# A change to a kernel

A Trainium2 kernel in raw Bass. Each change is traced through the code before it is run; then its result is given, and at the end why.

## The inputs

The reference program's inputs, by name, type and shape:

~~~text
x: float32 [1, 128, 128]
ctx_1024: float32 [1, 2048, 128]
mask_Bx1x1xS2_if1: int32 [1, 1, 1, 2048]
L0_xattn_w_sim: float32 [384]
L0_xattn_b_sim: float32 [1]
L0_xattn_W_qv: float32 [512, 128]
L0_xattn_b_qv: float32 [128]
L0_attn_Wq: float32 [128, 128]
L0_attn_bq: float32 [128]
L0_attn_Wk: float32 [128, 128]
L0_attn_bk: float32 [128]
L0_attn_Wv: float32 [128, 128]
L0_attn_bv: float32 [128]
L0_attn_Wo: float32 [128, 128]
L0_attn_bo: float32 [128]
L0_ffn_q_w: float32 [128, 128]
L0_ffn_q_b: float32 [128]
L0_ffn_k_w: float32 [128, 64]
L0_ffn_k_b: float32 [64]
L0_ffn_v_w: float32 [128, 64]
L0_ffn_v_b: float32 [64]
L0_ffn_o_w: float32 [128, 128]
L0_ffn_o_b: float32 [128]
L0_ffn_router_w: float32 [128, 8]
L0_ffn_router_b: float32 [8]
L0_ffn_w1: float32 [8, 128, 256]
L0_ffn_b1: float32 [8, 256]
L0_ffn_w2: float32 [8, 256, 128]
L0_ffn_b2: float32 [8, 128]
L1_xattn_Wq: float32 [128, 128]
L1_xattn_bq: float32 [128]
L1_xattn_Wk: float32 [128, 128]
L1_xattn_bk: float32 [128]
L1_xattn_Wv: float32 [128, 128]
L1_xattn_bv: float32 [128]
L1_xattn_Wo: float32 [128, 128]
L1_xattn_bo: float32 [128]
L1_attn_qkv_weight: float32 [384, 128]
L1_attn_proj_weight: float32 [128, 128]
L1_attn_proj_bias: float32 [128]
L1_ffn_q_nw: float32 [255, 128]
L1_ffn_q_nb: float32 [255]
L1_ffn_q_w1: float32 [256, 128, 16]
L1_ffn_q_b1: float32 [256, 16]
L1_ffn_q_w2: float32 [256, 16, 128]
L1_ffn_q_b2: float32 [256, 128]
L1_ffn_k_nw: float32 [255, 128]
L1_ffn_k_nb: float32 [255]
L1_ffn_k_w1: float32 [256, 128, 16]
L1_ffn_k_b1: float32 [256, 16]
L1_ffn_k_w2: float32 [256, 16, 128]
L1_ffn_k_b2: float32 [256, 128]
L1_ffn_v_nw: float32 [255, 128]
L1_ffn_v_nb: float32 [255]
L1_ffn_v_w1: float32 [256, 128, 16]
L1_ffn_v_b1: float32 [256, 16]
L1_ffn_v_w2: float32 [256, 16, 128]
L1_ffn_v_b2: float32 [256, 128]
L1_ffn_f_nw: float32 [255, 128]
L1_ffn_f_nb: float32 [255]
L1_ffn_f_w1: float32 [256, 128, 16]
L1_ffn_f_b1: float32 [256, 16]
L1_ffn_f_w2: float32 [256, 16, 128]
L1_ffn_f_b2: float32 [256, 128]
L2_xattn_W_q: float32 [128, 128]
L2_xattn_W_k: float32 [128, 128]
L2_xattn_W_v: float32 [128, 128]
L2_xattn_W_o: float32 [128, 128]
L2_xattn_b_o: float32 [128]
L2_attn_Wqkv: float32 [384, 128]
L2_attn_Wout: float32 [128, 128]
L2_attn_Wpos: float32 [16, 4]
L2_attn_coeffs: float32 [4, 101]
L2_ffn_ln1_scale: float32 [128]
L2_ffn_ln1_bias: float32 [128]
L2_ffn_w_qkv: float32 [128, 384]
L2_ffn_b_qkv: float32 [384]
L2_ffn_w_attnproj: float32 [128, 128]
L2_ffn_b_attnproj: float32 [128]
L2_ffn_ln2_scale: float32 [128]
L2_ffn_ln2_bias: float32 [128]
L2_ffn_w_gate: float32 [128, 8]
L2_ffn_b_gate: float32 [8]
L2_ffn_w_fc: float32 [8, 128, 512]
L2_ffn_b_fc: float32 [8, 512]
L2_ffn_w_fcproj: float32 [8, 512, 128]
L2_ffn_b_fcproj: float32 [8, 128]
L3_xattn_w_kv: float32 [128, 2048]
L3_xattn_w_q: float32 [128, 1024]
L3_xattn_w_out1: float32 [1024, 128]
L3_xattn_w_out2: float32 [128, 128]
L3_xattn_gamma: float32 [128]
L3_attn_Wq: float32 [128, 128]
L3_attn_Wk: float32 [128, 128]
L3_attn_Wv: float32 [128, 128]
L3_attn_Wm1: float32 [32, 128]
L3_attn_bm1: float32 [32]
L3_attn_Wm2: float32 [16, 32]
L3_attn_bm2: float32 [16]
L3_attn_Wproj: float32 [128, 128]
L3_attn_Wfc: float32 [512, 128]
L3_attn_Wcp: float32 [128, 512]
L3_ffn_conf_w: float32 [8, 128]
L3_ffn_conf_b: float32 [8]
L3_ffn_gate_w: float32 [8, 512, 128]
L3_ffn_up_w: float32 [8, 512, 128]
L3_ffn_down_w: float32 [8, 128, 512]
L3_ffn_wealth: float32 [8]
~~~

## The kernel

This version passes the check below. Parts that the changes do not touch are left out, as marked.

~~~python
from contextlib import ExitStack
import numpy as np
import concourse.bass as bass
from concourse import mybir
F32 = mybir.dt.float32
BF16 = mybir.dt.bfloat16
F32R = mybir.dt.float32r
I32 = mybir.dt.int32
ALU = mybir.AluOpType
ACT = mybir.ActivationFunctionType
AX = mybir.AxisListType
P = 128
# ... lines 13 to 47 left out
PACKS = {"first": FIRST, "const": CONST, "cols": COLS, "w_a": W_A, "w_l0f": W_L0F, "w_b": W_B, "w_c": W_C, "w_l2f": W_L2F, "w_l3f": W_L3F, "w_l3d": W_L3D}
STAGES = ("l0x", "l0a", "l0f", "l1x", "l1a", "l1f", "l2x", "l2a", "l2f", "l3x", "l3a", "l3f")
DEBUG = False
def width(pack):
    return sum(n for _, n in pack)
class Steps:
    def __init__(self, sem):
        self.sem, self.order, self.value, self.taken = sem, [], {}, 0
# ... lines 56 to 60 left out
    def at(self, name):
        return self.value[name]
# ... lines 63 to 66 left out
def build(nc, dram, out, scratch, dbg=None):
    ctx = ExitStack()
    with ctx:
        def sb(name, shape, dt=F32):
            return ctx.enter_context(nc.sbuf_tensor(name, shape, dt))
        def sem(name):
            return ctx.enter_context(nc.semaphore(name))
        ps = ctx.enter_context(nc.psum_tensor("banks", [P, 8, BANK], F32))
        tiles = {n: sb("p_" + n, [P, width(PACKS[n])]) for n in ("first", "const", "cols", "w_a")}
        rows_t = sb("p_rows", [P, width(ROWS)])
        REG = 8192
        region_at = -(-nc.sbuf_base // 32) * 32
        region = sb("region", [P, 3 * REG])
        ctxT = sb("ctxT", [P, CTX])
        keysT = sb("keysT", [P, CTX])
        values_t = sb("values", [P, CTX + 32])
        probs = sb("probs", [P, 2, CTX])
        probsT = sb("probsT", [P, 4, BANK])
        xs = sb("xs", [P, 2, P])
        xb = sb("xb", [P, P])
        xn = sb("xn", [P, P])
        xnT = sb("xnT", [P, P])
        tA = sb("tA", [P, P])
        tB = sb("tB", [P, P])
        tC = sb("tC", [P, P])
        tD = sb("tD", [P, P])
        tE = sb("tE", [P, P])
        tF = sb("tF", [P, P])
        tG = sb("tG", [P, P])
        st = sb("st", [P, 6])
        mv = sb("mv", [P, 4])
        half = sb("half", [P, 2])
        one = sb("one", [P, P])
        identb = sb("identb", [P, P], BF16)
        leaf_at = sb("leaf_at", [P, 4])
        leaf_no = sb("leaf_no", [P, 4], mybir.dt.uint32)
        causalb = sb("causalb", [P, P], BF16)
        small = sb("small", [P, 64])
        small2 = sb("small2", [P, 64])
        small3 = sb("small3", [P, 64])
        small4 = sb("small4", [P, 64])
        seen = sb("seen", [P, 4])
        nmax = sb("nmax", [P, H])
        wsum = sb("wsum", [P, 2, H])
        vaug = sb("vaug", [P, H * 9 + 32])
        values = values_t[:, 0:CTX].rearrange("p (t n) -> p t n", n=P)
        shared = sb("shared", [P, 16 * P])
        nodew = shared[:, 0:4 * NODES]
        nbias = shared[:, 8 * P:8 * P + 4 * NODES]
        U = ps[:, 6, :]
        at = {}
        for n, pack in (*((n, PACKS[n]) for n in tiles), ("rows", ROWS)):
            base = rows_t if n == "rows" else tiles[n]
            o = 0
            for name, w in pack:
                at[name if n != "w_a" else "w_" + name] = base[:, o:o + w]
                o += w
        def inside(base, pack):
            o = base
            for name, w in PACKS[pack]:
                at[pack + "." + name] = region[:, o:o + w]
                o += w
            return o
        leaves = {n: region[:, o:o + LEAF] for n, o in (("q", 0), ("v", LEAF), ("k", 2 * REG), ("f", 0))}
        w_b_at = 2 * REG - width(W_B) - width(W_C)
        assert w_b_at >= max(2 * LEAF, REG)
        inside(2 * REG, "w_l0f")
        inside(0, "w_l2f")
        inside(inside(w_b_at, "w_b"), "w_c")
        inside(0, "w_l3f")
        inside(2 * REG, "w_l3d")
        sbq_at = -(-nc.sbuf_base // 32) * 32
        sbq = sb("sbq", [P, CTX])
        def over(name, shape, offset):
            return nc.alloc_sbuf_tensor_at(name, shape, F32R, offset=offset)
        keys_r = {"l1x": over("keys_l1x", [P, 4, CTX], region_at + 4 * REG),
                  "l2x": over("keys_l2x", [P, 4, CTX], region_at + 8 * REG)}
        query_r = over("query_r", [P, CTX], sbq_at)
        query_lo = over("query_lo", [P, CTX], region_at + 8 * REG)
        ctx_hi = over("ctx_hi", [P, CTX], region_at + 8 * REG + 4 * CTX)
        ctx_lo = over("ctx_lo", [P, CTX], region_at + 8 * REG + 8 * CTX)
# ... lines 148 to 153 stand in the diff
                 ("x", "first", "const", "cols", "rows", "w_a", "ctxT", "ctx", "mask", "w_l0f", "l0f_b2", "node",
                  "leaf_q", "leaf_k", "leaf_v", "leaf_f", "w_b", "w_c", "w_l2f", "l2f_b2", "w_l3f", "w_l3d", "ctx2", "bias", "keys_l1x", "keys_l2x")}
        load_n = {}
        stored = sem("stored")
        bias_out = sem("bias_stored")
        linked = {"v": 0, "a": 0, "g": 0}
        def vl(dve, ins):
            linked["v"] += 1
            ins.then_inc(v_link, 1)
            dve.wait_ge(v_link, linked["v"])
        def al(act, ins):
            linked["a"] += 1
            ins.then_inc(a_link, 1)
            act.wait_ge(a_link, linked["a"])
        def gl(pool, ins):
            linked["g"] += 1
            ins.then_inc(g_link, 1)
            pool.wait_ge(g_link, linked["g"])
        parts = {"pe": [], "dve": [], "act": [], "pool": [], "sp": []}
        def on(engine):
            def add(f):
                parts[engine].append(f)
                return f
            return add
        def mm(o, lhsT, rhs, start=True, stop=True):
            return nc.tensor.matmul(o, lhsT, rhs, start=start, stop=stop)
        def tr(o, i, n=P):
            return nc.tensor.transpose(o, i, ident[0:n, 0:n])
        def bc(ap, axis, shape):
            return ap.unsqueeze(axis).broadcast_to(shape)
        x_at = {n: i % 2 for i, n in enumerate(STAGES)}
        def stack_keys(sp, tag, high):
            sp.wait_ge(A.sem, A.at((tag, "k", 3)))
            sp.wait_ge(G.sem, G.at((tag, "low")))
            for t in range(4):
                for part in range(3 if tag == "l1x" else 4):
                    src = (high if part < 2 else keysT[:, :])[32 * t:32 * t + 32, :]
                    load("keys_" + tag, keys_r[tag][32 * part:32 * part + 32, t, :].bitcast(F32), src)
                if tag == "l1x":
                    if t:
                        load("keys_" + tag, keys_r[tag][96:97, t, :].bitcast(F32), keys_r[tag][96:97, 0, :].bitcast(F32))
                    load("keys_" + tag, keys_r[tag][97:128, t, :].bitcast(F32), keysT[1:32, :])
        def load(name, dst, src):
            load_n[name] = load_n.get(name, 0) + 16
            nc.sync.dma_start(dst, src).then_inc(loads[name], 16)
        def loaded(eng, name):
            eng.wait_ge(loads[name], {"node": 32, "keys_l1x": 19 * 16, "keys_l2x": 256}.get(name, 16))
        @on("sp")
        def _(sp):
            load("x", xs[:, 0, :], dram["x"])
            load("first", tiles["first"][:, :], dram["first"])
            load("mask", keysT[96:97, :].bitcast(I32), dram["mask"])
            load("cols", tiles["cols"][:, :], dram["cols"])
            load("ctxT", ctxT[:, :], dram["ctxT"])
            load("rows", rows_t[:, :], dram["rows"].partition_broadcast(P))
            load("ctx", values, dram["ctx"])
            load("w_a", tiles["w_a"][:, :], dram["w_a"])
            load("const", tiles["const"][:, :], dram["const"])
            load("w_l0f", region[:, 2 * REG:2 * REG + width(W_L0F)], dram["w_l0f"])
            load("l0f_b2", b2rows, dram["l0f_b2"].partition_broadcast(P))
            sp.wait_ge(V.sem, V.at("d.3"))
            nc.sync.dma_start(scratch, dists[:, :]).then_inc(bias_out, 16)
            stack_keys(sp, "l1x", shared[:, :])
            loaded(sp, "keys_l1x")
            load("node", nodew, dram["node"])
            load("node", nbias, dram["nbias"].partition_broadcast(P))
            sp.wait_ge(V.sem, V.at("l1x.o"))
            load("w_b", region[:, w_b_at:w_b_at + width(W_B)], dram["w_b"])
            load("w_c", region[:, w_b_at + width(W_B):2 * REG], dram["w_c"])
            sp.wait_ge(T.sem, T.at(("o", "k")))
            stack_keys(sp, "l2x", probsT[:, :, :].rearrange("p a b -> p (a b)"))
            sp.wait_ge(T.sem, T.at(("o", "f")))
            load("w_l2f", region[:, 0:REG], dram["w_l2f"])
            sp.wait_ge(bias_out, 16)
            sp.wait_ge(V.sem, V.at("l1f.x"))
            hankel = bass.AP(scratch.tensor, 0, [[1, P], [255, H], [1, P]])
            load("bias", biases.rearrange("p (h t) -> p h t", h=H), hankel)
            sp.wait_ge(V.sem, V.at("l2x.o"))
            load("ctx2", values[:, :, 0:P], dram["ctx"])
            load("l2f_b2", b2rows, dram["l2f_b2"].partition_broadcast(P))
            sp.wait_ge(V.sem, V.at("l2f.x"))
            load("w_l3f", region[:, 0:REG], dram["w_l3f"])
            sp.wait_ge(T.sem, T.at(("l3x", "w", H - 1)))
            load("w_l3d", region[:, 2 * REG:2 * REG + width(W_L3D)], dram["w_l3d"])
        def norm_plan(tag):
            V.plan(tag + ".var", tag + ".xn")
            G.plan(tag + ".rstd")
        def norm_vector(dve, tag, src, eps=EPS):
            vl(dve, nc.vector.bn_stats(st[:, :], src))
            vl(dve, nc.vector.bn_aggr(mv[:, 0:2], st[:, :]))
            nc.vector.tensor_scalar(mv[:, 2:3], mv[:, 1:2], eps, None, ALU.add).then_inc(V.sem, V.now(tag + ".var"))
            dve.wait_ge(G.sem, G.at(tag + ".rstd"))
            nc.vector.tensor_scalar(xn[:, :], src, mv[:, 0:1], mv[:, 3:4], ALU.subtract,
                                    ALU.mult).then_inc(V.sem, V.now(tag + ".xn"))
        def norm_gpsimd(pool, tag):
            pool.wait_ge(V.sem, V.at(tag + ".var"))
            nc.gpsimd.tensor_tensor(mv[:, 3:4], mv[:, 2:3], half[:, 0:1], ALU.pow).then_inc(G.sem, G.now(tag + ".rstd"))
        def turn_plan(tag):
            T.plan(tag + ".turned")
            V.plan(tag + ".T")
        def turn_tensor(pe, tag, src, ready, bank=7, n=P):
            pe.wait_ge(V.sem, V.at(ready))
            tr(ps[0:n, bank, 0:P], src, P).then_inc(T.sem, T.now(tag + ".turned"))
        def turn_vector(dve, tag, dst, bank=7, n=P):
            dve.wait_ge(T.sem, T.at(tag + ".turned"))
            nc.vector.tensor_copy(dst[0:n, :], ps[0:n, bank, 0:P]).then_inc(V.sem, V.now(tag + ".T"))
        def start_vector(dve, tag, bias):
            norm_vector(dve, tag, xs[:, x_at[tag], :])
# ... lines 262 to 268 stand in the diff
            turn_plan(tag + ".xn")
        def end_vector(dve, tag, src, base, ready):
            dve.wait_ge(T.sem, T.at(ready))
            nc.vector.tensor_tensor(xs[:, 1 - x_at[tag], :], src, base, ALU.add).then_inc(V.sem, V.now(tag + ".x"))
        def ctx_plan(tag, nh, folded=False):
            T.plan((tag, "s", 0, 0), (tag, "s", 0, 1))
            V.plan((tag, "m", 0))
            for g in range(nh):
                more = g + 1 < nh
                if more:
                    T.plan((tag, "s", g + 1, 0), (tag, "s", g + 1, 1))
                T.plan((tag, "t", g, 0), (tag, "t", g, 1))
                if g:
                    T.plan((tag, "pv", g - 1, 2), (tag, "pv", g - 1, 3))
                if folded and g >= 2:
                    T.plan((tag, "w", g - 2))
                T.plan((tag, "pv", g, 0), (tag, "t", g, 2), (tag, "pv", g, 1), (tag, "t", g, 3))
                A.plan((tag, "x", g, 0), (tag, "x", g, 1), (tag, "e", g, 0), (tag, "e", g, 1))
                if more:
                    V.plan((tag, "m", g + 1))
                V.plan((tag, "e", g, 2), (tag, "e", g, 3))
                if folded and g:
                    V.plan((tag, "u", g - 1))
                if folded and g >= 2:
                    V.plan((tag, "a", g - 2))
                if nh == H and not folded and g and g % 4 == 0:
                    V.plan((tag, "g", g // 4 - 1))
            T.plan((tag, "pv", nh - 1, 2), (tag, "pv", nh - 1, 3))
            if folded:
                T.plan((tag, "w", nh - 2), (tag, "w", nh - 1))
                V.plan((tag, "u", nh - 1), (tag, "a", nh - 2), (tag, "a", nh - 1))
        def evacuated(eng, tag, g, c):
            steps = A if c < 2 else V
            eng.wait_ge(steps.sem, steps.at((tag, "e", g, c)))
        def ctx_tensor(pe, tag, nh, score, weigh_tile, between=None):
            def scores(h, half):
                if h:
                    pe.wait_ge(A.sem, A.at((tag, "x", h - 1, half)))
                for b in (2 * half, 2 * half + 1):
                    m = score(h, b)
                m.then_inc(T.sem, T.now((tag, "s", h, half)))
            def turn(g, c):
                pe.wait_ge(A.sem, A.at((tag, "x", g, c // 2)))
                n = 4 * g + c - 2
                if n >= 0:
                    evacuated(pe, tag, n // 4, n % 4)
                for j in range(4):
                    m = tr(ps[:, 4 + c % 2, j * P:(j + 1) * P], probs[:, g % 2, (4 * c + j) * P:(4 * c + j + 1) * P])
                m.then_inc(T.sem, T.now((tag, "t", g, c)))
            def weigh(g, c):
                evacuated(pe, tag, g, c)
                for j in range(4):
                    m = weigh_tile(g, 4 * c + j, probsT[:, c, j * P:(j + 1) * P])
                m.then_inc(T.sem, T.now((tag, "pv", g, c)))
            scores(0, 0)
            scores(0, 1)
            for g in range(nh):
                if g + 1 < nh:
                    scores(g + 1, 0)
                    scores(g + 1, 1)
                turn(g, 0)
                turn(g, 1)
                if g:
                    weigh(g - 1, 2)
                    weigh(g - 1, 3)
                if between is not None and g >= 2:
                    between(pe, g - 2)
                weigh(g, 0)
                turn(g, 2)
                weigh(g, 1)
                turn(g, 3)
            weigh(nh - 1, 2)
            weigh(nh - 1, 3)
            if between is not None:
                between(pe, nh - 2)
                between(pe, nh - 1)
        def evacuate(eng, tag, g, c):
            eng.wait_ge(T.sem, T.at((tag, "t", g, c)))
            if g:
                eng.wait_ge(T.sem, T.at((tag, "pv", g - 1, c)))
# ... lines 349 to 352 left out
        def ctx_vector(dve, tag, nh, scale, after=None):
# ... lines 354 to 434 left out
            for g in range(4):
                act.wait_ge(V.sem, V.at((tag, "sub", g)))
                p = probs[:, 1, g * BANK:(g + 1) * BANK]
                nc.scalar.activation(p, p, ACT.Exp, scale=scale).then_inc(A.sem, A.now((tag, "exp", g)))
        def spread_heads(dst, src, heads, n):
            return nc.vector.tensor_tensor(dst.rearrange("p (h t) -> p h t", h=H)[0:n], bc(src[0:n, :], 1, [n, H, P]),
                                           bc(heads[0:n, :], 2, [n, H, P]), ALU.mult)
        def top2(dve, vals, mask):
            mine, other = bc(vals, 2, [P, E, E]), bc(vals, 1, [P, E, E])
            v3 = small2[:, :].rearrange("p (a b) -> p a b", a=E)
            w3 = small3[:, :].rearrange("p (a b) -> p a b", a=E)
            nc.vector.tensor_tensor(w3, other, mine, ALU.is_gt)
            vl(dve, nc.vector.tensor_tensor(v3, other, mine, ALU.is_ge))
            vl(dve, nc.vector.tensor_tensor(small2[:, :], small2[:, :], at["before"], ALU.mult))
            vl(dve, nc.vector.tensor_tensor(small2[:, :], small2[:, :], small3[:, :], ALU.max))
            vl(dve, nc.vector.tensor_reduce(small3[:, 0:E], v3, AX.X, ALU.add))
            vl(dve, nc.vector.tensor_scalar(mask, small3[:, 0:E], 1.5, None, ALU.is_lt))
        def moe_plan(tag, midway=()):
            for g in range(tag_groups[tag] + 1):
                if g < tag_groups[tag]:
                    T.plan((tag, "h", g))
                    A.plan((tag, "a", g))
                if g == 4:
                    T.plan(*midway)
                if g:
                    T.plan((tag, "o", g - 1))
        tag_groups = {"l0f": 4, "l2f": 8, "l3f": 8}
        def moe_tensor(pe, tag, w_in, w_gate, w_out, xT, per, midway=None):
            ng = tag_groups[tag]
            def made(g):
                if w_gate is None:
                    pe.wait_ge(A.sem, A.at((tag, "a", g)))
                else:
                    pe.wait_ge(V.sem, V.at((tag, "g", g)))
            for g in range(ng + 1):
                if g < ng:
                    if g >= 2:
                        made(g - 2)
                    for j in range(4):
                        c = 4 * g + j
                        m = mm(ps[:, g % 2, j * P:(j + 1) * P], w_in[:, c * P:(c + 1) * P], xT)
                        if w_gate is not None:
                            m = mm(ps[:, 2 + g % 2, j * P:(j + 1) * P], w_gate[:, c * P:(c + 1) * P], xT)
                    m.then_inc(T.sem, T.now((tag, "h", g)))
                if g == 4 and midway is not None:
                    midway(pe)
                if g:
                    made(g - 1)
                    for j in range(4):
                        c = 4 * (g - 1) + j
                        e = c // per
                        m = mm(ps[:, 4 + e // 4, (e % 4) * P:(e % 4 + 1) * P],
                               probs[:, 1, (g - 1) % 2 * BANK + j * P:(g - 1) % 2 * BANK + (j + 1) * P],
                               w_out[:, c * P:(c + 1) * P], c % per == 0, c % per == per - 1)
                    m.then_inc(T.sem, T.now((tag, "o", g - 1)))
        def moe_scalar(act, tag, func, bias):
            for g in range(tag_groups[tag]):
                act.wait_ge(T.sem, T.at((tag, "h", g)))
                o = g % 2 * BANK
                if bias is None:
                    if g >= 2:
                        act.wait_ge(V.sem, V.at((tag, "g", g - 2)))
                    m = nc.scalar.activation(probs[:, 0, o:o + BANK], ps[:, g % 2, :], func)
                else:
                    if g >= 2:
                        act.wait_ge(T.sem, T.at((tag, "o", g - 2)))
                    for j in range(4):
                        m = nc.scalar.activation(probs[:, 1, o + j * P:o + (j + 1) * P], ps[:, g % 2, j * P:(j + 1) * P],
                                                 func, bias=bias[:, 4 * g + j:4 * g + j + 1])
                m.then_inc(A.sem, A.now((tag, "a", g)))
        def gate_vector(dve, tag, g):
            dve.wait_ge(A.sem, A.at((tag, "a", g)))
            if g >= 2:
                dve.wait_ge(T.sem, T.at((tag, "o", g - 2)))
            o = g % 2 * BANK
            nc.vector.tensor_tensor(probs[:, 1, o:o + BANK], probs[:, 0, o:o + BANK], ps[:, 2 + g % 2, :],
                                    ALU.mult).then_inc(V.sem, V.now((tag, "g", g)))
        G.plan("const")
        @on("pool")
        def _(pool):
# ... lines 515 to 520 stand in the diff
        def hidden_vector(dve):
            loaded(dve, "mask")
            z = probsT[96:97, :, :].rearrange("p a b -> p (a b)")
            vl(dve, nc.vector.tensor_scalar(z, keysT[96:97, :].bitcast(I32), 0.0, None, ALU.is_equal))
            vl(dve, nc.vector.tensor_reduce(seen[96:97, 0:1], z, AX.X, ALU.min))
            nc.vector.tensor_scalar(seen[96:97, 1:2], seen[96:97, 0:1], -1.0, 1.0, ALU.mult,
                                    ALU.add).then_inc(V.sem, V.now("mask.any"))
            dve.wait_ge(V.sem, V.at("mask.any"))
            nc.vector.tensor_scalar(keys_r["l1x"][96:97, 0, :], z, seen[96:97, 1:2], HIDDEN, ALU.mult,
                                    ALU.mult).then_inc(V.sem, V.now("mask.row"))
        ramped, steps = probs[0:4, 0, 0:64], probs[0:64, 0, 64:64 + H]
        def distance_tensor(pe, i):
            if i == 1:
                loaded(pe, "const")
                mm(ps[0:4, 5, 256:320], at["w_coeff"][0:64, :], at["ramp"][0:64, :]).then_inc(T.sem, T.now("d.1"))
                return
            pe.wait_ge(V.sem, V.at(f"d.{i - 1}"))
            if i == 2:
                mm(ps[0:64, 6, 256:256 + H], ramped, at["w_wpos"][0:4, :]).then_inc(T.sem, T.now("d.2"))
            else:
                mm(ps[0:H, 7, 128:128 + 255], steps, at["dist"][0:64, :]).then_inc(T.sem, T.now("d.3"))
        def distance_vector(dve, i):
            dve.wait_ge(T.sem, T.at(f"d.{i}"))
            o, src = ((ramped, ps[0:4, 5, 256:320]), (steps, ps[0:64, 6, 256:256 + H]),
                      (dists[:, :], ps[0:H, 7, 128:128 + 255]))[i - 1]
            nc.vector.tensor_copy(o, src).then_inc(V.sem, V.now(f"d.{i}"))
        def l0x():
            tag = "l0x"
            start_plan(tag)
            V.plan("l0x.q", "mask.any", "mask.row")
            G.plan("prelude")
            ctx_plan(tag, 1)
            V.plan("l0x.t")
            T.plan("l0x.row")
            V.plan("l0x.rowmax")
            A.plan("l0x.rowexp")
            V.plan("l0x.row")
            T.plan("l0x.batt")
            V.plan("l0x.batt")
            T.plan("l0x.bar")
            V.plan("l0x.bar")
            V.plan("l0x.rd")
            T.plan("l0x.rd")
            V.plan("l0x.prod")
            T.plan("d.1", "l0x.y")
            V.plan("d.1", "l0x.x")
            s = small4
            @on("pe")
            def _(pe):
                loaded(pe, "first")
                start_tensor(pe, tag)
                loaded(pe, "ctxT")
                pe.wait_ge(V.sem, V.at("l0x.q"))
                def weigh_tile(g, t, p):
                    if t == 0:
                        loaded(pe, "ctx")
                    return mm(ps[:, 6, 0:P], values[:, t, 0:P], p, t == 0, t == KT_N - 1)
                ctx_tensor(pe, tag, 1, lambda h, b: mm(ps[:, b, :], tA[:, :], ctxT[:, b * BANK:(b + 1) * BANK]),
                           weigh_tile)
                pe.wait_ge(V.sem, V.at("l0x.t"))
                tr(ps[0:1, 7, 0:P], s[:, 2:3]).then_inc(T.sem, T.now("l0x.row"))
                pe.wait_ge(V.sem, V.at("l0x.row"))
                mm(ps[:, 7, 128:129], tC[0:1, :], one[0:1, 0:1]).then_inc(T.sem, T.now("l0x.batt"))
                pe.wait_ge(V.sem, V.at("l0x.batt"))
                mm(ps[:, 7, 130:131], xn[:, :], s[:, 8:9]).then_inc(T.sem, T.now("l0x.bar"))
                pe.wait_ge(V.sem, V.at("l0x.rd"))
                mm(ps[:, 5, 0:P], tB[:, :], ident).then_inc(T.sem, T.now("l0x.rd"))
                pe.wait_ge(V.sem, V.at("l0x.prod"))
                loaded(pe, "w_a")
                distance_tensor(pe, 1)
                for i, f in enumerate((xnT, tD, tE, tF)):
                    m = mm(ps[:, 4, 0:P], f[:, :], at["w_l0x"][:, i * P:(i + 1) * P], i == 0, i == 3)
                m.then_inc(T.sem, T.now("l0x.y"))
            @on("dve")
            def _(dve):
                loaded(dve, "x")
                dve.wait_ge(G.sem, G.at("const"))
                start_vector(dve, tag, None)
                loaded(dve, "cols")
                dve.wait_ge(V.sem, V.at("l0x.xn.T"))
# ... lines 601 to 639 left out
            def _(pool):
                norm_gpsimd(pool, tag)
                loaded(pool, "first")
                loaded(pool, "const")
                nc.gpsimd.tensor_copy(identb[:, :], ident)
                nc.gpsimd.tensor_copy(causalb[:, :], at["causal"]).then_inc(G.sem, G.now("prelude"))
        def l0a():
# ... lines 647 to 685 left out
            def _(dve):
                dve.wait_ge(V.sem, V.at("l0x.x"))
                loaded(dve, "const")
# ... lines 689 to 710 left out
        def l0f():
            tag = "l0f"
            keys_plan("l1x")
            start_plan(tag)
            T.plan("l0f.qkv")
            V.plan("l0f.qkv")
            G.plan(("l1x", "low"))
            values_plan("l1x")
            self_plan(tag)
            T.plan("l0f.mla")
            V.plan("l0f.mla")
            turn_plan("l0f.mla")
            T.plan("l0f.route")
            V.plan("l0f.rmax")
            A.plan("l0f.rexp")
            V.plan("l0f.comb")
            moe_plan(tag)
            V.plan("l0f.x")
            s = small4
            @on("pe")
            def _(pe):
                keys_tensor(pe, "l1x", at["w_l1x_k"], (0, 1, 2, 3))
                start_tensor(pe, tag)
                pe.wait_ge(V.sem, V.at("l0f.xn.T"))
                mm(ps[0:64, 4, 0:P], at["w_l0f_q"], xnT[:, :])
                mm(ps[0:64, 5, 0:P], at["w_l0f_k"], xnT[:, :])
                mm(ps[:, 6, 0:64], xnT[:, :], at["w_l0f_v"]).then_inc(T.sem, T.now("l0f.qkv"))
                values_tensor(pe, "l1x", at["w_l1x_v"], (0, 1, 2, 3), tuple(("k", b) for b in range(4)))
                pe.wait_ge(V.sem, V.at("l0f.qkv"))
                pe.wait_ge(A.sem, A.at(("l1x", "v", 3)))
                self_tensor(pe, tag, 64, 4, tC, probs[:, 0, :])
                pe.wait_ge(V.sem, V.at("l0f.o.T"))
                mm(ps[:, 7, 0:P], tB[0:64, :], at["w_l0f_o"][0:64, :]).then_inc(T.sem, T.now("l0f.mla"))
                turn_tensor(pe, "l0f.mla", tC[:, :], "l0f.mla", 6)
                pe.wait_ge(V.sem, V.at("l0f.mla.T"))
                mm(ps[:, 7, 0:E], tD[:, :], at["w_l0f_r"]).then_inc(T.sem, T.now("l0f.route"))
# ... lines 747 to 749 left out
            def _(dve):
                dve.wait_ge(V.sem, V.at("l0a.x"))
                start_vector(dve, tag, None)
                dve.wait_ge(T.sem, T.at("l0f.qkv"))
# ... lines 754 to 758 left out
                spread_heads(probs[:, 0, :], tD, at["hm4"], 64).then_inc(V.sem, V.now("l0f.qkv"))
                self_vector(dve, tag, 64, 4)
                dve.wait_ge(T.sem, T.at("l0f.mla"))
                nc.vector.tensor_tensor(tC[:, :], ps[:, 7, 0:P], at["l0f_ob"], ALU.add).then_inc(V.sem, V.now("l0f.mla"))
                turn_vector(dve, "l0f.mla", tD, 6)
                route_vector(dve, "l0f", at["l0f_rb"])
# ... lines 765 to 769 left out
                nc.vector.tensor_scalar(s[:, 48:56], s[:, 32:40], s[:, 42:43], 0.3, ALU.mult,
                                        ALU.mult).then_inc(V.sem, V.now("l0f.comb"))
# ... lines 772 to 775 left out
            def _(act):
# ... lines 777 to 780 left out
                route_scalar(act, "l0f")
# ... lines 782 to 831 left out
        def keys_gpsimd(pool, tag, high):
            pool.wait_ge(A.sem, A.at((tag, "k", NB - 1)))
            nc.gpsimd.tensor_tensor(keysT[:, :], keysT[:, :], high[:, :], ALU.subtract).then_inc(G.sem, G.now((tag, "low")))
# ... lines 835 to 850 left out
        def cross(tag, before, w, scale, masked, q_bias, v_bias, o_bias, pack):
# ... lines 852 to 857 left out
            G.plan(*((tag, "q", t) for t in range(1, 4)))
# ... lines 859 to 871 left out
            def _(pe):
# ... lines 873 to 879 left out
                def score(h, b):
                    if h % 4 == 0 and b == 0:
                        queries = G if h else V
# ... lines 883 to 962 left out
            def _(pool):
                norm_gpsimd(pool, tag)
                pool.wait_ge(V.sem, V.at(tag + ".qs"))
                for t in range(1, 4):
                    spread(nc.gpsimd, t).then_inc(G.sem, G.now((tag, "q", t)))
# ... lines 968 to 1110 left out
        def l1f():
# ... lines 1112 to 1114 left out
            G.plan("l1f.sd")
            V.plan("l1f.xx")
            G.plan("l1f.xx")
# ... lines 1118 to 1123 left out
            G.plan(("l2x", "low"))
# ... lines 1125 to 1165 left out
            def _(dve):
# ... lines 1167 to 1173 left out
                dve.wait_ge(G.sem, G.at("l1f.sd"))
                nc.vector.tensor_scalar(mv[:, 2:3], mv[:, 3:4], 1e-5, None, ALU.add).then_inc(V.sem, V.now("l1f.xx"))
                dve.wait_ge(G.sem, G.at("l1f.xx"))
# ... lines 1177 to 1215 left out
            def _(pool):
                norm_gpsimd(pool, "l1f")
                pool.wait_ge(V.sem, V.at("l1f.sd"))
                nc.gpsimd.tensor_tensor(mv[:, 3:4], mv[:, 2:3], half[:, 1:2], ALU.pow).then_inc(G.sem, G.now("l1f.sd"))
                pool.wait_ge(V.sem, V.at("l1f.xx"))
                nc.gpsimd.tensor_tensor(mv[:, 3:4], mv[:, 2:3], half[:, 0:1], ALU.pow).then_inc(G.sem, G.now("l1f.xx"))
# ... lines 1222 to 1228 left out
        def l2a():
# ... lines 1230 to 1233 left out
            G.plan("l3x.split")
# ... lines 1235 to 1269 left out
            def _(pool):
                norm_gpsimd(pool, tag)
                gl(pool, nc.gpsimd.tensor_copy(ctx_hi[:, :], ctxT[:, :]))
                nc.gpsimd.tensor_tensor(ctx_lo[:, :], ctxT[:, :], ctx_hi[:, :].bitcast(F32),
                                        ALU.subtract).then_inc(G.sem, G.now("l3x.split"))
        def l2f():
# ... lines 1276 to 1301 left out
            def _(pe):
                pe.wait_ge(G.sem, G.at("prelude"))
# ... lines 1304 to 1395 left out
        def l3x():
# ... lines 1397 to 1403 left out
            G.plan("l3a.wide")
# ... lines 1405 to 1416 left out
            def _(pe):
# ... lines 1418 to 1431 left out
                pe.wait_ge(G.sem, G.at("l3x.split"))
# ... lines 1433 to 1508 left out
            def _(pool):
# ... lines 1510 to 1517 left out
                m.then_inc(G.sem, G.now("l3a.wide"))
                norm_gpsimd(pool, "l3xo")
        def l3a():
# ... lines 1521 to 1547 left out
            G.plan("l3a.rstd", "l3a.sel", "l3a.rs")
            @on("pe")
            def _(pe):
# ... lines 1551 to 1553 left out
                pe.wait_ge(G.sem, G.at("l3a.wide"))
# ... lines 1555 to 1564 left out
                pe.wait_ge(G.sem, G.at("l3a.sel"))
# ... lines 1566 to 1586 left out
            def _(dve):
# ... lines 1588 to 1616 left out
                dve.wait_ge(G.sem, G.at("l3a.rs"))
# ... lines 1618 to 1635 left out
            def _(pool):
                norm_gpsimd(pool, tag)
                nc.gpsimd.tensor_copy(probsT[0:H, 0:2, :].rearrange("p a (h n) -> p (a h) n", n=64),
                                      bc(ident[0:H, 0:H], 2, [H, H, 64])).then_inc(G.sem, G.now("l3a.sel"))
                pool.wait_ge(V.sem, V.at("l3a.ss"))
                nc.gpsimd.tensor_tensor(mv[:, 3:4], mv[:, 2:3], half[:, 0:1], ALU.pow).then_inc(G.sem, G.now("l3a.rs"))
# ... lines 1642 to 1699 left out
        dists = sb("dists", [H, 255])
# ... lines 1701 to 1703 left out
        l0f()
        cross("l1x", "l0f.x", lambda n: at["w_l1x_" + n], float(1.0 / np.sqrt(P)), True, at["l1x_bq"], at["l1x_bv"],
# ... lines 1706 to 1755 left out
def constants():
# ... lines 1757 to 1771 left out
    c["before"] = np.tile((e[None, :] < e[:, None]).reshape(1, E * E), (P, 1))
# ... lines 1773 to 1785 left out
    return {name: np.concatenate([c[n].astype(f).reshape(P, w) for n, w in pack], axis=1)
            for name, pack in (("first", FIRST), ("const", CONST))}
# ... lines 1788 to 1863 left out
~~~

## The check

Each version is built for the chip and then run in the instruction-level simulator with its race detector on. The run must end, and the outputs must be finite and agree with the reference within bounds. A version can fail by a data race, a semaphore race, a deadlock, NaN or inf, wrong values, a read of memory that it has not written, or a refusal by the build. The simulator fills memory that was never written with NaN and refuses most reads of bytes that still belong to an earlier tile.

## Change 1, to the kernel above

~~~diff
--- before.py
+++ after.py
@@ -148,6 +148,7 @@
         w_vo = region[:, 2 * REG + 3 * CTX:3 * REG]
         b2rows = sbq[:, 8 * P:]
         ident = at["ident"]
+        warmb = sb("warmb", [P, P], BF16)
         T, V, A, G = (Steps(sem(n)) for n in ("tensor_steps", "vector_steps", "scalar_steps", "gpsimd_steps"))
         v_link, a_link, g_link = sem("vector_link"), sem("scalar_link"), sem("gpsimd_link")
         loads = {n: sem("loaded_" + n) for n in
@@ -262,7 +263,13 @@
             if bias is not None:
                 nc.vector.tensor_tensor(xb[:, :], xs[:, x_at[tag], :], bias, ALU.add)
             turn_vector(dve, tag + ".xn", xnT)
+        def warm(n):
+            for _ in range(n):
+                nc.tensor.matmul(ps[:, 3, 0:P], warmb[:, :], warmb[:, :], start=True, stop=True)
         def start_tensor(pe, tag):
+            if tag == "l0x":
+                pe.wait_ge(G.sem, G.at("const"))
+            warm(16)
             turn_tensor(pe, tag + ".xn", xn[:, :], tag + ".xn")
         def start_plan(tag):
             norm_plan(tag)
@@ -515,6 +522,7 @@
             nc.gpsimd.memset(half[:, 0:1], -0.5)
             nc.gpsimd.memset(half[:, 1:2], 0.5)
             nc.gpsimd.memset(one[:, :], 1.0)
+            nc.gpsimd.memset(warmb[:, :], 1.0)
             nc.gpsimd.memset(values_t[:, CTX:], 0.0)
             nc.gpsimd.memset(vaug[:, H * 9:], 0.0)
             nc.gpsimd.memset(vaug[:, 0:H * 9], 1.0).then_inc(G.sem, G.now("const"))
~~~

### Trace

1. Hunks in order.
 - Hunk 1 adds `warmb`, an SBUF tile [128,128] BF16, 256 bytes per partition, allocated after `sbq`.
 - Hunk 2 adds `warm(n)`, which issues n matmuls into `ps[:, 3, 0:P]` (PSUM bank 3, all 128 partitions, columns 0..127) with no increment. `start_tensor` gets a wait on `G.at("const")` for tag "l0x" only, then `warm(16)` before `turn_tensor`, for every tag.
 - Hunk 3 adds a Pool memset of `warmb` to 1.0, ahead of the memset that increments "const".

2. Operands and space. Both operands are BF16 in SBUF, 128 columns each. The output is 128 fp32 columns in one bank, so the instruction is legal. `warmb` comes after `region` and `sbq`, so `region_at` and `sbq_at` do not move. The total cannot be formed from the printed lines, and the growth is 256 bytes.

3. Is `warmb` written before PE reads it? The memset is on the Pool queue, and three later memsets end with `.then_inc(G.sem, G.now("const"))`. The Trainium skill's GPSIMD page says each core takes its share of instruction N+1 only after finishing its share of N, and completion needs all eight cores with writes landed. So the count on the last memset covers `warmb`. PE waits `G.at("const")` in l0x, and later stages follow on the same PE queue. No value is added to G's plan, and "const" is planned just before the Pool block, so the count stands. Deadlock question: these memsets wait on nothing that the diff adds.

4. First trip, tag "l0x". PE runs `loaded(pe, "first")`, the const wait, 16 matmuls into bank 3, then the transpose into bank 7. Does anything else use bank 3 then? The next printed use is `scores(0, 1)`, b = 2 and 3, `mm(ps[:, b, :], tA[:, :], ...)`, on PE itself, after `V.at("l0x.q")`. It starts with start=True, so the warm values are replaced. Matmuls complete in program order, so this trip is clean. The idle results are never read.

5. A later trip, tag "l0f". The PE block reads:
 `keys_tensor(pe, "l1x", at["w_l1x_k"], (0, 1, 2, 3))`
 `start_tensor(pe, tag)`
 The key product comes first and is given banks 0, 1, 2, 3. The body of `keys_tensor` is left out, but the call's bank tuple and the later call `values_tensor(pe, "l1x", at["w_l1x_v"], (0, 1, 2, 3), tuple(("k", b) for b in range(4)))` show the use: the same four banks, each guarded by step ("k", b). `stack_keys` waits `A.at((tag, "k", 3))` before it reads `keysT`, so ScalarE produces step ("k", 3), evacuating the fourth bank of the tuple, bank 3, into `keysT`.

6. What orders the warm matmuls after that evacuation? In `start_tensor` for "l0f" the `if tag == "l0x"` branch is skipped, so no wait stands before `warm(16)`. `turn_tensor`'s `pe.wait_ge(V.sem, V.at(ready))` comes after the 16 matmuls and concerns `xn`. The guard ("k", 3) is taken in `values_tensor`, after `start_tensor` and `qkv`. A wait inside `keys_tensor` for ("k", 3) could not be seen, but the guard passed to `values_tensor` would then have nothing to do, and the old transpose went to bank 7 with no need of one.

7. Hand run. PE issues the key matmul for b = 3 into bank 3, which raises T's step. ScalarE must first wait for that step and then read 512 columns of bank 3, after working through b = 0, 1, 2. Meanwhile PE goes straight into the first warm matmul, which overwrites columns 0..127 of bank 3 with 128.0. Sixteen such writes follow. The read of bank 3 is ordered after the key matmul only, and nothing orders it against the warm writes. The Trainium skill's PSUM page states that a TensorE write and a ScalarE read of one bank × quadrant at once is a collision, same bytes or not. Here the bytes overlap too, and columns 0..127 of the keys would be lost.

8. Remaining places. The other stages' `start_tensor` calls stand in lines left out. A preceding `keys_tensor` for "l2x" may give the same picture, but this is not decided here. "l0f" is reached in every run.

9. Weighing. The unordered pair is certain: PE's warm write to `ps[:, 3, 0:P]` in l0f against ScalarE's evacuation ("l1x", "k", 3). Wrong keys would follow from it, but the race detector meets the pair first. Space, `warmb` initialisation and the semaphore counts give no earlier fault. The forecast is a data race in PSUM bank 3 at the start of l0f.

Verdict before the run: it fails with a data race (chance of passing: 4 in 100).

### Result

The version failed with a data race.

~~~text
PsumBankConflict: PSUM bank conflict (core 0): Activation READ(banks) and the earlier PE WRITE(banks) both use PSUM bank 3, partitions 0-31, and nothing orders them: the earlier instruction is PE instruction #109 and engine Activation is only synchronized with PE instructions through #93.
Prior Instruction I-197 :  PE Matmult out=[dt.float32@banks_set+1536:[[4096, 128], [1, 128]]] in=[dt.bfloat16@warmb_set:[[128, 128], [1, 128]], dt.bfloat16@warmb_set:[[128, 128], [1, 128]]] start_tensor_calc=True stop_tensor_calc=True tile_size=(128, 128) tile_position=(0, 0) 
Current Instruction I-5283 : ACT Activation wait:S[tensor_steps]>=30 out=[dt.float32@keysT_set+1536:[[2048, 128], [1, 512]]] in=[dt.float32@banks_set+1536:[[4096, 128], [1, 512]], dt.float32@p_cols_set+24:[[62, 128], [1, 1]], 1, 0] func=ActivationFunctionType.Identity 
~~~

## Why change 1 failed

Another version passed the same check. Against the failing version:

~~~diff
--- before.py
+++ after.py
@@ -269,7 +269,8 @@
         def start_tensor(pe, tag):
             if tag == "l0x":
                 pe.wait_ge(G.sem, G.at("const"))
-            warm(16)
+            if tag not in ("l0f", ):
+                warm(8)
             turn_tensor(pe, tag + ".xn", xn[:, :], tag + ".xn")
         def start_plan(tag):
             norm_plan(tag)
~~~

In `l0f` PE runs `keys_tensor(pe, "l1x", at["w_l1x_k"], (0, 1, 2, 3))` and then `start_tensor`, whose `warm(16)` writes `ps[:, 3, 0:P]` before any wait. ScalarE, after `tensor_steps` >= 30, reads element offset 1536 = 3 × 512, bank 3, 512 columns, into `keysT`. The message says Activation is synchronized with PE through #93, while the write is #109. 109 − 93 = 16, so #109 is likely the last of the sixteen warm matmuls that directly follow the key matmul.

The deciding rule is the PSUM page's: two engines on one bank × quadrant must be ordered, whatever the columns. PE's only visible guards on `("k", b)` come later, in the `values_tensor` call. Before the change no printed PE instruction between the two calls wrote bank 3: the transpose went to bank 7 and `qkv` to banks 4, 5 and 6.

The repair's `if tag not in ("l0f", ):` removes the write at this place, which cures the pair; going from 16 to 8 would not. A chip would be harmed: the skill page gives `PSUM_COLLISION`, status 1004 and wrong reads, and a warm write that comes early puts 128.0 over keys in columns 0..127. Not run on a chip.

The trace in hindsight. Steps 5 to 7 decided it: keys in banks 0 to 3, no wait before `warm(16)`, and ScalarE ordered after the key matmul only. Steps 5 and 6 inferred the evacuation and the missing wait from the call's tuples, as the bodies of `keys_tensor` and `values_tensor` are left out; the message confirms both, showing the Activation write to `keysT` at 1536 and a PE write that came before the read with nothing ordering the two. Step 8 left the other stages open, "l2x" keys among them: the passing version still warms bank 3 in every other stage that calls `start_tensor`, with 8 matmuls, and the checker found no conflict. That says nothing about the chip.

To carry over. When dummy matmuls are added to a helper shared by several stages, check at each call which engine may still be reading the PSUM bank they write, and whether PE has already waited for that read.
